# A change to a kernel

A Trainium2 kernel in raw Bass. Each change is traced through the code before it is run; then its result is given, and at the end why.

## The inputs

The reference program's inputs, by name, type and shape:

~~~text
x: float32 [3125, 256]
src: int32 [50000]
dst: int32 [50000]
edge_weight: float32 [50000]
L0_gnn_weight1: float32 [64, 256]
L0_gnn_weight2: float32 [64, 256]
L0_gnn_gamma: float32 [256]
L0_gnn_beta: float32 [256]
L0_ffn_W_gat: float32 [256, 16]
L0_ffn_att_src: float32 [4, 4]
L0_ffn_att_dst: float32 [4, 4]
L0_ffn_b_gat: float32 [16]
L0_ffn_ln_gamma: float32 [16]
L0_ffn_ln_beta: float32 [16]
L0_ffn_W1: float32 [4, 256, 512]
L0_ffn_b1: float32 [4, 512]
L0_ffn_W2: float32 [4, 512, 256]
L0_ffn_b2: float32 [4, 256]
L0_ffn_edge_index: int32 [2, 32768]
L1_gnn_W_qkv: float32 [256, 768]
L1_gnn_b_qkv: float32 [768]
L1_gnn_W_out: float32 [256, 256]
L1_gnn_b_out: float32 [256]
L1_ffn_gate_w: float32 [256, 16]
L1_ffn_gate_b: float32 [16]
L1_ffn_w1: float32 [16, 256, 512]
L1_ffn_b1: float32 [16, 512]
L1_ffn_w2: float32 [16, 512, 256]
L1_ffn_b2: float32 [16, 256]
L1_ffn_gamma: float32 [256]
L1_ffn_beta: float32 [256]
~~~

## The kernel

This version passes the check below. Parts that the changes do not touch are left out, as marked.

~~~python
from contextlib import ExitStack
import concourse.bass as bass
from concourse import mybir
F32 = mybir.dt.float32
BF16 = mybir.dt.bfloat16
I32 = mybir.dt.int32
ALU = mybir.AluOpType
ACT = mybir.ActivationFunctionType
AX = mybir.AxisListType.X
P = 128
N = 3125
D = 256
# ... lines 13 to 31 left out
GI = 16
# ... lines 33 to 76 left out
def kernel_body(nc, x, src, dst, edge_weight, g0_w1, g0_w2, g0_gamma, g0_beta, f0_wgat,
# ... lines 78 to 114 left out
    with top:
# ... lines 116 to 993 left out
        def gnn0_dense():
            ctx, sb, ps, sem = phase()
            with ctx:
# ... lines 997 to 1014 left out
                with nc.Block() as block:
# ... lines 1016 to 1071 left out
                    def _(pe):
                        def sums(g):
                            hold(pe, added, g + 1)
                            for s in range(GT):
                                if not zero(g) or s >= 2:
                                    hold(pe, columns, g * GT + max(s - 1, 0))
                                nc.tensor.transpose(psT[:, s % 2, 0:P], nx[:, s, 0:P], ident[:, :])
                                nc.tensor.transpose(psT[:, s % 2, P:D], nx[:, s, P:D], ident[:, :]).then_inc(turned, 1)
                        loop(pe, NG, sums)
# ... lines 1081 to 1877 left out
        def attention_phase(nbrU, dlN, tile_u, Qs, acc):
# ... lines 1879 to 1881 left out
            QU = 4
            HP, RING, LAG = GI // QU, 2 * GI // QU, 5
# ... lines 1884 to 1886 left out
            with ctx:
# ... lines 1888 to 1907 left out
                def began(b, off):
                    return not isinstance(b, int) or RING * b + off >= 0
                def later(n, least):
                    return not isinstance(n, int) or n >= least
                with nc.Block() as block:
# ... lines 1913 to 1934 left out
                                    hold(sp, args, g - 1)
                                    hold(sp, starred, 2 * (g - 2) + 1)
                                sp.dma_start(pen[:, s, :], pen_tab[bass.ds(g, 1), :, :].rearrange("a p w -> p (a w)")).then_inc(pen_in[s], 16)
                                sp.dma_start(gate[:, s, :, :, :].rearrange("p n h i -> p (n h i)"), gate_tab[bass.ds(g, 1), :]).then_inc(pen_in[s], 16)
                        loop(sp, TRIPS, body)
                    @block.vector
                    def _(dve):
                        c = Count(dve, chain)
                        flat = lambda t: t.rearrange("p h i -> p (h i)")
                        c.inc(v.memset(high[:, :, GI:GI + 1], -BIG))
                        c.inc(v.memset(Cf[:, :, :], -BIG))
                        c.inc(v.memset(acc[:, :, :], 0.0))
                        c.wait()
                        def products(b, k):
                            s, u, q = k // HP, k % HP * QU, RING * b + k
                            hold(dve, kv_in[k], 16 * QU * (b + 1))
                            hold(dve, expanded, q + 1)
                            v.tensor_tensor(KV[:, s, u:u + QU, 0:D], KV[:, s, u:u + QU, 0:D], psQ[:, k % 2, :].rearrange("p (x d) -> p x d", d=D),
                                            ALU.mult).then_inc(q_read, 1)
                        def scores(b, k):
                            s, u, q = k // HP, k % HP * QU, RING * b + k
                            hold(dve, q_read, q + 1)
                            v.tensor_reduce(S[:, s, u:u + QU, :], KV[:, s, u:u + QU, 0:D].rearrange("p x (h c) -> p x h c", c=DH), AX, ALU.add).then_inc(scored, 1)
                        def unit_ends(b, k):
                            g, o = 2 * b + k // HP, 1 - k // HP
                            hold(dve, pen_in[o], 32 * (b if o else b + 1))
                            hold(dve, rows_s, g)
                            v.tensor_tensor_scan(F[:, :], pen[:, o, 0:P], psM[:, 0:P], -BIG, ALU.add, ALU.max).then_inc(ends, 1)
                            v.tensor_tensor_scan(R[:, ::-1], pen[:, o, 1:P + 1][:, ::-1], psM[:, 0:P][:, ::-1], -BIG, ALU.add, ALU.max).then_inc(ends, 1)
                        def across(b, k):
                            g, o = 2 * b + k // HP, 1 - k // HP
                            row_of = lambda j: psM[0:1, j * P:(j + 1) * P].rearrange("p (i h) -> p h i", h=H)
                            c.inc(v.tensor_copy(low[:, :, 0:1], Cf[:, :, GI:GI + 1]))
                            hold(dve, rowed, g)
                            c.inc(v.tensor_copy(low[:, :, 1:GI + 1], row_of(1)))
                            c.inc(v.tensor_copy(high[:, :, 0:GI], row_of(2)))
                            hold(dve, chain, c.base + c.n)
                            c.inc(v.tensor_tensor_scan(flat(Cf[:, :, :]), flat(gate[:, o, 0, :, :]), flat(low[:, :, :]), -BIG, ALU.add, ALU.max))
                            c.inc(v.tensor_tensor_scan(flat(Cb[:, :, :])[:, ::-1], flat(gate[:, o, 1, :, :])[:, ::-1], flat(high[:, :, :])[:, ::-1], -BIG, ALU.add, ALU.max))
                            hold(dve, chain, c.base + c.n)
                            v.tensor_copy(turned[:, 0, :, :].rearrange("p i h -> p h i"), Cf[:, :, 0:GI]).then_inc(carried, 1)
                            v.tensor_copy(turned[:, 1, :, :].rearrange("p i h -> p h i"), Cb[:, :, 1:GI + 1]).then_inc(carried, 1)
                        def maxima(b, k):
                            g, o = 2 * b + k // HP, 1 - k // HP
                            hold(dve, cols_s, g)
                            c.inc(v.tensor_copy(colS[:, :], psM[:, 3 * P:3 * P + 2]))
                            hold(dve, chain, c.base + c.n)
                            c.inc(v.tensor_tensor_scan(F[:, :], pen[:, o, 0:P], psM[:, 0:P], colS[:, 0:1], ALU.add, ALU.max))
                            c.inc(v.tensor_tensor_scan(R[:, ::-1], pen[:, o, 1:P + 1][:, ::-1], psM[:, 0:P][:, ::-1], colS[:, 1:2], ALU.add, ALU.max))
                            hold(dve, chain, c.base + c.n)
                            c.inc(v.tensor_tensor(M[:, :], F[:, :], R[:, :], ALU.max))
                            hold(dve, chain, c.base + c.n)
                            c.inc(v.tensor_scalar(fac[:, :], colS[0:H, 0:1], M[0:H, 0:1], 0.0, ALU.subtract, ALU.min))
                            c.inc(v.tensor_tensor(A[:, :], psM[:, 0:P], M[:, :], ALU.subtract))
                            hold(dve, chain, c.base + c.n)
                            dve.sem_inc(args, 1)
                        def tiles_of(b, k):
                            q = RING * b + k - LAG - 1
                            return [dve.value_load(tile_u[0:1, bass.ds(QU * q + 2 * x, 1)], min_val=0, max_val=NT - 1) for x in range(2)]
                        def add(b, k, x, t):
                            n = 2 * (RING * b + k - LAG - 1) + x
                            hold(dve, outs, n + 1)
                            if later(n, 1):
                                hold(dve, added, n)
                            if x == 0 and (k - LAG - 1) % HP == 0:
                                g = 2 * b + (k - LAG - 1) // HP
                                if not later(g, 1):
                                    dve.sem_inc(rescaled, 1)
                                else:
                                    hold(dve, exd, g + 1)
                                    tile = acc[:, bass.ds(t, 1), :].rearrange("p a (h c) -> p (a h) c", h=H)
                                    v.tensor_tensor(tile, tile, facS[:, :].unsqueeze(2).broadcast_to([P, H, C1]), ALU.mult).then_inc(rescaled, 1)
                                    hold(dve, rescaled, g + 1)
                            v.tensor_tensor(row(acc, t), row(acc, t), psO[:, x, 0:AW], ALU.add).then_inc(added, 1)
                        def weigh(b, k):
                            slot = (k - LAG) % RING
                            s, u = slot // HP, slot % HP * QU
                            hold(dve, exd, 2 * b + (k - LAG) // HP + 1)
                            v.tensor_tensor(msg[:, k % 2, :, :, 0:DH], KV[:, s, u:u + QU, D:2 * D].rearrange("p x (h c) -> p x h c", c=DH),
                                            ex[:, s, u:u + QU, :].unsqueeze(3).broadcast_to([P, QU, H, DH]), ALU.mult).then_inc(weighed, 1)
# ... lines 2015 to 2023 stand in the diff
                                unit_ends(b, k)
                            if past and j == 1:
                                maxima(b, k)
                            if summing:
                                add(b, k, 0, t[0])
                            if new:
                                scores(b, k)
                            if past and j == 0:
# ... lines 2032 to 2038 stand in the diff
                            for k in range(RING):
                                step(b, k)
                            if c.n < PER:
                                dve.sem_inc(chain, PER - c.n)
                                c.n = PER
                        loop(dve, TRIPS, body)
                        c.end(TRIPS)
                        for k in range(LAG + 1):
                            step(TRIPS, k, False)
                        dve.wait_ge(added, NU // 2)
                        heads = acc[:, :, :].rearrange("p t (h c) -> p (t h) c", c=C1)
                        c.seq(v.tensor_scalar(den[:, :], heads[:, :, DH], 1e-30, None, ALU.max))
                        c.seq(v.reciprocal(den[:, :], den[:, :]))
                        c.seq(v.tensor_tensor(heads[:, :, 0:DH], heads[:, :, 0:DH], den[:, :].unsqueeze(2).broadcast_to([P, NT * H, DH]), ALU.mult))
                    @block.tensor
                    def _(pe):
                        def turn_hots(b, k):
                            n, at = RING * b + k + 2, (k + 2) % RING * QU
                            hold(pe, hots, n + 1)
                            if later(n, 1):
                                hold(pe, evac, n)
                            for x in range(QU):
                                ins = nc.tensor.transpose(psT[:, x * P:(x + 1) * P], hot[:, at + x, :], ident[:, :])
                            ins.then_inc(quads, 1)
                        def expand(b, k):
                            q = RING * b + k + 1
                            hold(pe, evac, q + 1)
                            if later(q, 2):
                                hold(pe, q_read, q - 1)
                            for x in range(QU):
                                if x % 2 == 0:
                                    t = pe.value_load(tile_u[0:1, bass.ds(QU * q + x, 1)], min_val=0, max_val=NT - 1)
                                ins = nc.tensor.matmul(psQ[:, (k + 1) % 2, x * D:(x + 1) * D], hotT[:, (k + 1) % 2, x * P:(x + 1) * P],
                                                       Qs[:, bass.ds(t, 1), :].rearrange("p a d -> p (a d)"), start=True, stop=True)
                            ins.then_inc(expanded, 1)
                        def out(b, k):
                            q, slot = RING * b + k - LAG, (k - LAG) % RING
                            hold(pe, weighed, q + 1)
                            hold(pe, dens, q + 1)
                            for x in range(QU):
                                if x % 2 == 0 and later(q, 1):
                                    hold(pe, added, 2 * (q - 1) + x // 2 + 1)
                                ins = nc.tensor.matmul(psO[:, x // 2, 0:AW], hot[:, QU * slot + x, :], msg[:, k % 2, x, :, :].rearrange("p h c -> p (h c)"),
                                                       start=(x % 2 == 0), stop=(x % 2 == 1))
                                if x % 2:
                                    ins.then_inc(outs, 1)
# ... lines 2085 to 2090 stand in the diff
                                    hold(pe, exd, g - 1)
                                nc.tensor.transpose(psM[:, 0:P], S[:, o, :, :].rearrange("p i h -> p (i h)"), ident[:, :]).then_inc(rows_s, 1)
                            if new:
                                expand(b, k)
                            if past and j == 0:
                                hold(pe, ends, 2 * g)
                                nc.tensor.matmul(psM[0:1, P:2 * P], F[:, P - 1:P], ident[:, :], start=True, stop=True)
                                nc.tensor.matmul(psM[0:1, 2 * P:3 * P], R[:, 0:1], ident[:, :], start=True, stop=True).then_inc(rowed, 1)
                            if new:
                                turn_hots(b, k)
                            if past and j == 0:
                                hold(pe, carried, 2 * g)
                                for n in range(2):
                                    ins = nc.tensor.matmul(psM[:, 3 * P + n:3 * P + n + 1], turned[0:1, n, :, :].rearrange("p i h -> p (i h)"), ones[0:1, 0:1],
                                                           start=True, stop=True)
                                ins.then_inc(cols_s, 1)
                            if past and j == 1:
                                hold(pe, exps, g)
# ... lines 2109 to 2115 stand in the diff
                        turn_hots(0, -1)
                        def body(b):
                            for k in range(RING):
                                step(b, k)
                        loop(pe, TRIPS, body)
                        for k in range(LAG):
                            step(TRIPS, k, False)
                    @block.scalar
                    def _(act):
                        def one_hots(b, k):
                            n, at = RING * b + k + 2, (k + 2) % RING * QU
                            if later(n, RING):
                                hold(act, outs, 2 * (n - RING) + 2)
                            for x in range(QU):
                                a.activation(away[:, x, :], iota_free[:, :], ACT.Square, bias=dlN[:, bass.ds(QU * n + x, 1)]).then_inc(squared, 1)
                            hold(act, squared, QU * (n + 1))
                            a.activation(hot[:, at:at + QU, :], away[:, :, :], ACT.Relu, bias=ones[:, 0:1], scale=-1.0).then_inc(hots, 1)
                        def lay_hots(b, k):
                            n = RING * b + k + 2
                            hold(act, quads, n + 1)
                            if later(n, 2):
                                hold(act, expanded, n - 1)
                            a.copy(hotT[:, k % 2, :], psT[:, :]).then_inc(evac, 1)
                        def cut_node(b, k):
                            o = 1 - k // HP
                            hold(act, pen_in[o], 32 * (b if o else b + 1))
                            a.activation(star[:, 1, :], iota_free[0:H, :], ACT.Square, bias=pen[0:H, o, PW - 1:PW]).then_inc(starred, 1)
                            hold(act, starred, 2 * (2 * b + k // HP) - 1)
                            a.activation(star[:, 0, :], star[:, 1, :], ACT.Relu, bias=ones[0:H, 0:1], scale=-1.0).then_inc(starred, 1)
                            hold(act, starred, 2 * (2 * b + k // HP))
                            a.activation(star[:, 1, :], star[:, 0, :], ACT.Identity, bias=ones[0:H, 0:1], scale=-1.0)
                        def exponents(b, k):
                            g = 2 * b + k // HP
                            hold(act, args, g)
                            a.activation(E[:, :], A[:, :], ACT.Exp, scale=SCALE)
                            a.activation(fac[:, :], fac[:, :], ACT.Exp, scale=SCALE).then_inc(fac_out, 1)
                            hold(act, fac_out, g)
                            a.mul(diag[:, :], ident[0:H, 0:H], fac[:, 0:1]).then_inc(exps, 1)
                        def lay_exponents(b, k):
                            g, o = 2 * b + k // HP, 1 - k // HP
                            hold(act, backs, g)
                            if later(g, 2):
                                hold(act, rescaled, g - 1)
                            if later(g, 3):
                                hold(act, weighed, HP * (g - 2))
                            a.copy(facS[:, :], psM[:, 3 * P + 4:3 * P + 4 + H])
                            a.copy(ex[:, o, :, :].rearrange("p i h -> p (i h)"), psM[:, P:2 * P]).then_inc(exd, 1)
                        def sums(b, k):
                            q, slot = RING * b + k - LAG, (k - LAG) % RING
                            s, u = slot // HP, slot % HP * QU
                            hold(act, exd, 2 * b + (k - LAG) // HP + 1)
                            if later(q, 2):
                                hold(act, outs, 2 * (q - 1))
# ... lines 2169 to 2174 stand in the diff
                                cut_node(b, k)
                            if past and j == 1:
                                exponents(b, k)
                            if new:
# ... lines 2179 to 2185 stand in the diff
                            lay_hots(0, k)
                        def body(b):
                            for k in range(RING):
                                step(b, k)
                        loop(act, TRIPS, body)
                        for k in range(LAG):
                            step(TRIPS, k, False)
        def out_phase(agg):
            H, DH = 8, 32
            ctx, sb, ps, sem = phase()
            with ctx:
                XNR = sb("XNR", [P, NT, D])
                wo, bo = sb("wo", [P, 2, D]), sb("bo", [P, D])
                u, ut = sb("u", [P, GT, D]), sb("ut", [P, 2, GT, P])
                psT, psO = ps("psT", [P, 2, 512]), ps("psO", [P, 2, 512])
                w_in, summed, turned, columns, done, added, chain = (sem(n) for n in ("w_in", "summed", "turned", "columns", "done", "added", "chain"))
                with nc.Block() as block:
                    @block.sync
                    def _(sp):
                        sp.dma_start(wo[:, :, :], g1_wout.rearrange("(k p) n -> p k n", p=P)).then_inc(w_in, 16)
                        sp.dma_start(bo[:, :], g1_bout.partition_broadcast(P)).then_inc(w_in, 16)
                        sp.dma_start(XNR[:, :, :], table_rows(xn_tab)).then_inc(w_in, 16)
                    @block.vector
                    def _(dve):
                        dve.wait_ge(w_in, 48)
                        def body(g):
                            if not zero(g):
                                hold(dve, turned, g * GT)
                            for s in range(GT):
                                t = g * GT + s
                                v.tensor_tensor(u[:, s, :].rearrange("p (c h) -> p c h", h=H), row(agg, t).rearrange("p (h c) -> p c h", h=H)[:, 0:DH, :],
                                                row(XNR, t).rearrange("p (c h) -> p c h", h=H), ALU.add).then_inc(summed, 1)
                            for s in range(GT):
                                t = g * GT + s
                                v.tensor_tensor(row(X, t), row(X, t), bo[:, :], ALU.add).then_inc(chain, 1)
                            for s in range(GT):
                                t = g * GT + s
                                hold(dve, done, t + 1)
                                hold(dve, chain, t + 1)
                                v.tensor_tensor(row(X, t), row(X, t), psO[:, s % 2, 0:D], ALU.add).then_inc(added, 1)
                        loop(dve, NG, body)
                    @block.tensor
                    def _(pe):
                        pe.wait_ge(w_in, 48)
                        def body(g):
                            for s in range(GT):
                                hold(pe, summed, g * GT + s + 1)
                                if not zero(g) or s >= 2:
                                    hold(pe, columns, g * GT + max(s - 1, 0))
                                nc.tensor.transpose(psT[:, s % 2, 0:P], u[:, s, 0:P], ident[:, :])
                                nc.tensor.transpose(psT[:, s % 2, P:D], u[:, s, P:D], ident[:, :]).then_inc(turned, 1)
                            for s in range(GT):
                                hold(pe, columns, g * GT + s + 1)
                                if not zero(g) or s >= 2:
                                    hold(pe, added, g * GT + max(s - 1, 0))
                                for k in range(2):
                                    ins = nc.tensor.matmul(psO[:, s % 2, 0:D], ut[:, k, s, :], wo[:, k, :], start=(k == 0), stop=(k == 1))
                                ins.then_inc(done, 1)
                        loop(pe, NG, body)
                    @block.scalar
                    def _(act):
                        def body(g):
                            for s in range(GT):
                                hold(act, turned, g * GT + s + 1)
                                if not zero(g):
                                    hold(act, done, g * GT)
                                a.copy(ut[:, :, s, :], psT[:, s % 2, 0:D].rearrange("p (k c) -> p k c", k=2)).then_inc(columns, 1)
                        loop(act, NG, body)
        start_phase()
        i_ctx = ExitStack()
        with i_ctx:
            nbrU = keep_sb(i_ctx, "nbrU", [P, NU], I32)
            dlN = keep_sb(i_ctx, "dlN", [P, NU + UP])
            tile_u = keep_sb(i_ctx, "tile_u", [P, NU + UP], I32)
            g_ctx = ExitStack()
            with g_ctx:
                srcI, dlI, wI = (keep_sb(g_ctx, n, [P, NI]) for n in ("srcI", "dlI", "wI"))
                tile_row = keep_sb(g_ctx, "tile_row", [P, NI], I32)
                items_phase(srcI, dlI, wI, tile_row, key_rows, nbrU, dlN, tile_u, goal_rows)
                XN = keep_sb(g_ctx, "XN0", [P, NT, D])
# ... lines 2266 to 2344 left out
~~~

## The check

Each version is built for the chip and then run in the instruction-level simulator with its race detector on. The run must end, and the outputs must be finite and agree with the reference within bounds. A version can fail by a data race, a semaphore race, a deadlock, NaN or inf, wrong values, a read of memory that it has not written, or a refusal by the build. The simulator fills memory that was never written with NaN and refuses most reads of bytes that still belong to an earlier tile.

## Change 1, to the kernel above

~~~diff
--- before.py
+++ after.py
@@ -2015,9 +2015,11 @@
                         PER = 2 * (5 + 6)
                         def step(b, k, new=True):
                             j, past = k % HP, began(b, k - HP) and (new or k < HP)
-                            summing = began(b, k - LAG - 1)
+                            summing, weighing = began(b, k - LAG - 1), began(b, k - LAG) and (new or k < LAG)
                             if summing:
                                 t = tiles_of(b, k)
+                            if weighing and j != 1:
+                                weigh(b, k)
                             if new:
                                 products(b, k)
                             if past and j == 0:
@@ -2032,7 +2034,7 @@
                                 across(b, k)
                             if summing:
                                 add(b, k, 1, t[1])
-                            if began(b, k - LAG) and (new or k < LAG):
+                            if weighing and j == 1:
                                 weigh(b, k)
                         def body(b):
                             c.at(b, PER)
@@ -2085,6 +2087,8 @@
                         def step(b, k, new=True):
                             j, past = k % HP, began(b, k - HP) and (new or k < HP)
                             g, o = 2 * b + k // HP, 1 - k // HP
+                            if began(b, k - LAG) and j != 1:
+                                out(b, k)
                             if past and j == 0:
                                 hold(pe, scored, RING * b + k)
                                 if later(g, 2):
@@ -2109,7 +2113,7 @@
                                 nc.tensor.matmul(psM[:, 3 * P + 4:3 * P + 4 + H], star[:, 1, :], ident[0:H, 0:H], start=True, stop=False)
                                 nc.tensor.matmul(psM[:, 3 * P + 4:3 * P + 4 + H], star[:, 0, :], diag[:, :], start=False, stop=True)
                                 nc.tensor.transpose(psM[:, P:2 * P], E[:, :], ident[:, :]).then_inc(backs, 1)
-                            if began(b, k - LAG):
+                            if began(b, k - LAG) and j == 1:
                                 out(b, k)
                         turn_hots(0, -2)
                         expand(0, -1)
@@ -2169,6 +2173,8 @@
                             a.copy(msg[:, k % 2, :, :, DH], ex[:, s, u:u + QU, :]).then_inc(dens, 1)
                         def step(b, k, new=True):
                             j, past = k % HP, began(b, k - HP) and (new or k < HP)
+                            if began(b, k - LAG) and j != 1:
+                                sums(b, k)
                             if new:
                                 one_hots(b, k)
                             if past and j == 0:
@@ -2179,7 +2185,7 @@
                                 lay_hots(b, k)
                             if past and j == 1:
                                 lay_exponents(b, k)
-                            if began(b, k - LAG):
+                            if began(b, k - LAG) and j == 1:
                                 sums(b, k)
                         for k in range(-2, 0):
                             one_hots(0, k)
~~~

### Trace

1. The diff, hunk by hunk.
 - DVE `step`, top: names `weighing`, and runs `weigh(b, k)` first in the step when `j != 1`. It touches msg, KV, ex, and the semaphores exd and weighed.
 - DVE `step`, bottom: `weigh` stays last only for `j == 1`.
 - PE `step`, top: `out(b, k)` runs first when `j != 1`. It touches psO, hot, msg, and waits on weighed, dens and added; it increments outs.
 - PE `step`, bottom: `out` stays last only for `j == 1`.
 - ACT `step`, top and bottom: `sums(b, k)` is split the same way. It touches `msg[..., DH]`, ex, exd, outs and dens.
 - No shape, buffer, bank or operand changes; only issue order on three queues.

2. Constants. `GI = 16`, `QU = 4`, so HP = 4, RING = 8, LAG = 5. Write Q = 8b + k for the global step. Step Q weighs and outputs quad Q-5, and `add` handles quad Q-6. `j` is Q mod 4. Each of `weigh`, `sums` and `out` starts at Q = 5, since `began` asks for 8b + k - 5 >= 0.

3. Does the moved `weigh` ask for exponents too early? It holds `exd` at `2 * b + (k - LAG) // HP + 1`. `lay_exponents` raises exd to g at the step Q = 4g + 1. Q = 5 needs 1, given in step 5 itself, and that call stays last because j is 1. Q = 6, 7 and 8 need 1, already given. Q = 9 needs 2, given in step 9 by ACT, again with j = 1. Q = 12 needs (7)//4 + 1 = 2, already given. The split on `j == 1` matches the exponents exactly, for `sums` on ACT too.

4. Can the two msg slots be overwritten early? For quad q the slot is k % 2, last used by quad q-2. `sums` holds `outs` at 2(q-1), which is both halves of quads 0 to q-2. For Q = 8, q = 3, that is 4, met by out(1) in PE step 6 and earlier. The DVE's own msg columns have no outs wait inside `weigh`. They follow the DVE's earlier `add` calls: before step 8 starts, step 7 has run add for quad 1 with `hold(dve, outs, n + 1)` = outs 4 at x = 1. That covers out(1), the last reader of the slot for quad 3. The DVE is strict FIFO, so this wait precedes the moved `weigh`.

5. PE, the moved `out`. Its waits: weighed q+1, dens q+1, and, for x = 0, `hold(pe, added, 2 * (q - 1) + x // 2 + 1)`. That last value counts `add` of quad q-1, half 0. In step Q, q-1 = Q-6, so the increment comes from the DVE in the same step Q, not an earlier one. So the DVE must reach `add(b, k, 0, t[0])` in step Q while the PE stands at the top of its step Q. What precedes that line on the DVE?

6. First trips.
 - Q = 5: j = 1, `out(0)` is last on PE; `later(0, 1)` is false, so no wait on added.
 - Q = 6: PE top is out(1), x = 0 waits for added 1. DVE step 6: weigh(1), products, which needs expanded 7 (from `expand` in PE step 5, `q = RING * b + k + 1` = 6, the seventh increment), then add(quad 0, 0), which needs outs 1 from PE step 5. j = 2, so neither unit_ends nor maxima stands between. added becomes 1 and PE goes on; x = 2 waits for added 2, given after `scores`, which needs only the DVE's q_read. Fine.
 - Q = 7: out(2) waits for added 3 and 4. DVE step 7: weigh(2), products (expanded 8, from PE step 6), add(quad 1) with outs 3 and 4 from out(1) in PE step 6. Fine.

7. ACT over the same steps: `one_hots` at Q = 7 has n = 9 and holds outs 2(9-8)+2 = 4, from out(1) in PE step 6. It does not close a loop.

8. Q = 8, so b = 1, k = 0, j = 0. `past` is true, since 8 - 4 >= 0, and g = 2.
 - PE, first: `out`, q = 3. x = 0: `hold(pe, added, 2 * 2 + 0 + 1)` = 5. Only after it come `hold(pe, scored, ...)` and the transpose of S into `psM[:, 0:P]` with `.then_inc(rows_s, 1)`.
 - DVE: weigh(3), products(8), then `if past and j == 0: unit_ends(b, k)`. It does `hold(dve, rows_s, g)`, that is rows_s >= 2. Only after that comes `add(b, k, 0, t[0])`, n = 2(8 - 6) + 0 = 4, whose increment takes added from 4 to 5.

9. Could another increment meet either wait? rows_s is raised in the printed lines once per j = 0 step by the PE transpose: 1 at Q = 4 and 2 at Q = 8. The second stands behind out(3) on the PE queue; a PE wait blocks the sequencer, and matmuls go in program order, as the Trainium skill states of TensorE. added after step 7 is 4: quads 0 and 1, two each. The fifth is quad 2, half 0, in DVE step 8, behind unit_ends. So PE waits for DVE's add and DVE waits for PE's transpose. Neither can move.

10. Why the earlier version passes this point: there `out(3)` came last on PE, after the transpose raised rows_s, so unit_ends went ahead and the DVE reached both adds. Only k in j = 0 is hit: at j = 1 `out` is still last, and at j = 2 and 3 the DVE has no PE wait before add that lies behind `out`.

11. Is step 8 always reached? If TRIPS were 1, `step(TRIPS, 0, False)` in the tail is still Q = 8: past holds through `k < HP`, and `out` and unit_ends both run. With a symbolic b, `began` and `later` answer true, so the same waits appear. `hold` itself is not printed; its use here is a wait for the given count, and no offset reading makes the added and rows_s counts come earlier. At Q = 4, by contrast, `began(0, -1)` is false, so no out stands in front.

12. Weighing. The exponent timing and msg slot checks close, and no new operand or space arises. The circle at Q = 8 between `hold(pe, added, 5)` in the moved `out` and `hold(dve, rows_s, 2)` in unit_ends is certain on every schedule, and nothing before it fails in the printed lines. The forecast is a deadlock at the first j = 0 step with output work.

Verdict before the run: it deadlocks (chance of passing: 3 in 100).

### Result

The version deadlocked.

~~~text
DeadlockException: Deadlock detected!
simulate(): machine quiescent with 5 timeline(s) still parked — deadlock:
  Core 0: DVE waits for PE, PE waits for DVE.
  The program has branches, so an instruction said to be still to come may never run.
  Core 0: DVE is stuck at I-9538 (EventSemaphore, just before kernel.py:1962): rows_s_20 (Sem120) is 1 and must be >= 2. PE I-10903 (Matmult, kernel.py:2096) would add 1, but comes 10 instructions after I-10886, where PE is stuck; 2 more instructions would add to it.
  Core 0: PE is stuck at I-10886 (EventSemaphore, just before kernel.py:2083): added_20 (Sem138) is 4 and must be >= 5. DVE I-9549 (TensorTensor, kernel.py:2008) would add 1, but comes 7 instructions after I-9538, where DVE is stuck; 27 more instructions would add to it.
  Core 0: PL is stuck at I-9194 (EventSemaphore, just before kernel.py:1919): weighed_20 (Sem135) is 4 and must be >= 5. DVE I-9521 (TensorTensor, kernel.py:2013) adds 1 on each pass of its loop, and DVE is stuck in that loop at I-9538; 12 more instructions would add to it.
  Core 0: ACT is stuck at I-11804 (EventSemaphore, just before kernel.py:2142): quads_20 (Sem115) is 10 and must be >= 11. PE I-10973 (Matmult, kernel.py:2063) would add 1, but comes 38 instructions after I-10886, where PE is stuck; 7 more instructions would add to it.
  Core 0: SP is stuck at I-9304 (EventSemaphore, just after kernel.py:1938): args_20 (Sem130) is 1 and must be >= 2. DVE I-9654 (EventSemaphore, just after kernel.py:1988) would add 1, but comes 54 instructions after I-9538, where DVE is stuck; 2 more instructions would add to it.
~~~

## Trying a fix

Steps 8 and 9 found this circle: DVE stuck with rows_s_20 at 1 of 2, PE with added_20 at 4 of 5, at the moved `out`. At j = 0, `out` must follow `rowed` too: its second half needs `add(b, k, 1, t[1])`, which stands behind `across`.

~~~diff
--- before.py
+++ after.py
@@ -2088,5 +2088,5 @@
                             j, past = k % HP, began(b, k - HP) and (new or k < HP)
                             g, o = 2 * b + k // HP, 1 - k // HP
-                            if began(b, k - LAG) and j != 1:
+                            if began(b, k - LAG) and j > 1:
                                 out(b, k)
                             if past and j == 0:
@@ -2101,4 +2101,6 @@
                                 nc.tensor.matmul(psM[0:1, P:2 * P], F[:, P - 1:P], ident[:, :], start=True, stop=True)
                                 nc.tensor.matmul(psM[0:1, 2 * P:3 * P], R[:, 0:1], ident[:, :], start=True, stop=True).then_inc(rowed, 1)
+                            if began(b, k - LAG) and j == 0:
+                                out(b, k)
                             if new:
                                 turn_hots(b, k)
~~~

At Q = 8 the PE now raises rows_s and rowed before `out`, so unit_ends, across and both adds can run and added reaches 6. The new call stands outside `past`, so the tail's k = 4 still outputs its quad, and no count changes. ACT needs outs only from earlier PE steps. The remaining risk is a race over the earlier msg writes, but the adds' outs waits cover the slot, so a pass is likely. Chance of passing: 90 in 100.

The patched version passed the check.

The run confirms that the circle is gone and that no race or wrong value shows; the patched version was not run on a chip. The patch cures the fault. It gives up the front place of `out` at j = 0 only: the call now follows `rowed`, though still ahead of `turn_hots`. Another place to mend is the DVE step, with both adds of a j = 0 step in front of `unit_ends`.

## Why change 1 failed

The deciding rule is in the code: each engine's queue stops at its wait, so a block may be moved ahead of another only if none of its waits depends on what the other signals. Before the change, `out` stood last in the PE step, behind every signal that the DVE needs to reach its two adds. A chip would hang too; the Trainium skill lists unsatisfiable semaphore waits as a cause of hangs.

The trace in hindsight. The forecast was right, by the real cause. Steps 5, 8 and 9 decided it.

The trace did not name a second circle at the same step: the second half of `out` waits for added 6, which comes only after `across`, and `across` needs `rowed`. The patched version opens both circles. The trace's remark that `hold` is not printed is settled, since both waits appear in the message with the counts assumed.

To carry over. When a consumer is moved to the front of one engine's step, list every count it waits for and check that the producer's queue has, before that increment, no wait, direct or through another engine, on something the moved block now delays; do so for each half separately.
